# A change to a kernel

A Trainium2 kernel in Tile. Each change is traced through the code before it is run; then its result is given, and at the end why.

## The inputs

The reference program's inputs, by name, type and shape:

~~~text
x: float32 [8, 256, 1024]
ctx_4096: float32 [8, 256, 1024]
mask_BxS2_bf1: bool [8, 256]
L0_xattn_Wq: float32 [1024, 1024]
L0_xattn_Wout: float32 [1024, 1024]
L0_xattn_ln_gamma: float32 [1024]
L0_xattn_ln_beta: float32 [1024]
~~~

## The kernel

This version passes the check below.

~~~python
import math
from contextlib import ExitStack
from functools import partial
import concourse.bass as bass
import concourse.tile as tile
from concourse import mybir
from concourse.bass import ds, ts
from concourse.masks import make_identity
from concourse._compat import with_exitstack
F32 = mybir.dt.float32
U8 = mybir.dt.uint8
AF = mybir.ActivationFunctionType
ALU = mybir.AluOpType
P = 128
HEADS = 32
LN_EPS = 1e-5
MASKED = 3.0e38
NO_SCORE = 1.0e38
@with_exitstack
def xattn_kernel(
    ctx: ExitStack,
    tc: tile.TileContext,
    x: bass.AP,
    kv: bass.AP,
    mask: bass.AP,
    wq_: bass.AP,
    woT: bass.AP,
    gamma: bass.AP,
    beta: bass.AP,
    out: bass.AP,
):
    nc = tc.nc
    B, S, D = x.shape
    T = mask.shape[2]
    HD = D // HEADS
    NC = D // P
    NQ = NC
    NH = P // HD
    NS = S // P
    NT = T // P
    NO = D // 512
    K = 32
    NA = P // K
    NI = T // (2 * K)
    assert NH == 4 and NS == 2 and NT == 2 and S == 256 and T == 256 and NA == 4
    NEG_SCALE = -1.0 / math.sqrt(HD)
    N = B * NQ
    const = ctx.enter_context(tc.tile_pool(name="const", bufs=1))
    xp = ctx.enter_context(tc.tile_pool(name="xp", bufs=2))
    rp = ctx.enter_context(tc.tile_pool(name="rp", bufs=4))
    lnp = ctx.enter_context(tc.tile_pool(name="lnp", bufs=2))
    kp = ctx.enter_context(tc.tile_pool(name="kp", bufs=2))
    vp = ctx.enter_context(tc.tile_pool(name="vp", bufs=2))
    atp = ctx.enter_context(tc.tile_pool(name="atp", bufs=3))
    ep = ctx.enter_context(tc.tile_pool(name="ep", bufs=4))
    ptp = ctx.enter_context(tc.tile_pool(name="ptp", bufs=3))
    asp = ctx.enter_context(tc.tile_pool(name="asp", bufs=2))
    up = ctx.enter_context(tc.tile_pool(name="up", bufs=1))
    sm = ctx.enter_context(tc.tile_pool(name="sm", bufs=8))
    dram = ctx.enter_context(tc.tile_pool(name="dram", bufs=1, space=bass.MemoryType.DRAM))
    PS = bass.MemoryType.PSUM
    ps_s = ctx.enter_context(tc.tile_pool(name="ps_s", bufs=4, space=PS))
    ps_v = ctx.enter_context(tc.tile_pool(name="ps_v", bufs=2, space=PS))
    ps_q = ctx.enter_context(tc.tile_pool(name="ps_q", bufs=1, space=PS))
    ps_o = ctx.enter_context(tc.tile_pool(name="ps_o", bufs=1, space=PS))
    NK = D // P // 2
    ring = const.tile([P, NK, NK, P], F32, tag="ring", name="ring")
    ident = ring[:, 0, 0, :]
    make_identity(nc, ident)
    mhalf = const.tile([P, NS], F32, tag="mhalf", name="mhalf")
    nc.gpsimd.memset(mhalf, -0.5)
    ctx.enter_context(tc.manual_schedule())
    busy = ps_s.tile([P, P], F32, tag="sc", name="busy")
    for _ in range(29):
        nc.tensor.transpose(busy, ident, ident)
    xs, ks, vs, rs = {}, {}, {}, {}
    def load_x(b, s, h=None):
        if b not in xs:
            xs[b] = xp.tile([P, NS, D], F32, tag="x", name=f"x_{b}")
        cols = ds(0, D) if h is None else ts(h, 512)
        nc.sync.dma_start(xs[b][:, s, cols], x[b, ts(s, P), cols])
    def load_k(n):
        b, g = divmod(n, NQ)
        ks[n] = kp.tile([P, 2, T], F32, tag="k", name=f"k_{n}")
        nc.sync.dma_start(
            ks[n], kv[b, g // 2, :, : 2 * T].rearrange("p (g t) -> p g t", g=2)
        )
    def load_v(n):
        b, g = divmod(n, NQ)
        vs[n] = vp.tile([P, NI, P], F32, tag="v", name=f"v_{n}")
        nc.sync.dma_start(
            vs[n],
            kv[b, g // 2, :, ds(2 * T + n % 2 * NI * P, NI * P)].rearrange("p (i v) -> p i v", i=NI),
        )
    def load_res(b, s, h):
        rs[b, s, h] = rp.tile([P, 512], F32, tag="r", name=f"r_{b}_{s}_{h}")
        nc.sync.dma_start(rs[b, s, h], x[b, ts(s, P), ts(h, 512)])
    gam = const.tile([P, NC], F32, tag="gam", name="gam")
    bet = const.tile([P, NC], F32, tag="bet", name="bet")
    gs = const.tile([P, NC], F32, tag="gs", name="gs")
    qa = const.tile([P, NQ, S + 1], F32, tag="qa", name="qa")
    wq = const.tile([P, NC, NC, P], F32, tag="wq", name="wq")
    sums_x = const.tile([P, 2, NK, NA, K], F32, tag="sx", name="sx")
    kept = {
        name: dram.tile([P, NK, NK * P], F32, tag=name, name=f"kept_{name}")
        for name in ("T1", "T3")
    }
    w_t4 = const.tile([P, NK, NK, P], F32, tag="t4", name="t4")
    wo = const.tile([P, 7, NK, 512], F32, tag="wo", name="wo")
    B11, B21, B22, T1, T2, T3, T4 = range(7)
    B12 = T1
    def load_wq(o):
        nc.sync.dma_start(wq[:, o], wq_[o])
    def load_wo(which, pair):
        k, h = {B11: (0, 0), B21: (1, 0), B12: (0, 1), B22: (1, 1)}[which]
        rows = woT[ds((NK * k + 2 * pair) * P, 2 * P), ts(h, 512)]
        nc.sync.dma_start(
            wo[:, which, ts(pair, 2)], rows.rearrange("(c p) q -> p c q", c=2)
        )
    def sum_wo(which, c):
        a, b, op = {
            T3: (B22, B12, ALU.subtract), T2: (T3, B11, ALU.add),
            T4: (B21, T2, ALU.subtract), T1: (B12, B11, ALU.subtract),
        }[which]
        nc.gpsimd.tensor_tensor(wo[:, which, c], wo[:, a, c], wo[:, b, c], op)
    mks = {}
    def load_mask(b):
        mk = sm.tile([P, 2, T], U8, tag="mk", name=f"mk_{b}", bufs=1)
        nc.sync.dma_start(mk, mask[:, b : b + 2].to_broadcast([P, 2, T]))
        mks[b], mks[b + 1] = mk[:, 0], mk[:, 1]
    nc.scalar.dma_start(gam, gamma)
    nc.scalar.dma_start(bet, beta)
    for s in range(NS):
        for h in range(2):
            load_x(0, s, h)
    load_wq(0)
    load_k(0)
    load_mask(0)
    load_x(1, 0)
    load_wq(1)
    load_x(1, 1)
    for o in range(2, 5):
        load_wq(o)
    load_k(2)
    load_v(0)
    load_v(1)
    for o in range(5, 8):
        load_wq(o)
    for which, pair in ((B12, 0), (B22, 0), (B11, 0), (B12, 1), (B22, 1), (B11, 1)):
        load_wo(which, pair)
    xnTs, mvs, rstds = {}, {}, {}
    sts = {}
    def ln_stats(b, s, parts=range(3), later=None):
        if s == 0 and 0 in parts:
            mvs[b] = sm.tile([P, NS, 2], F32, tag="mv", name=f"mv_{b}", bufs=2)
            rstds[b] = sm.tile([P, NS], F32, tag="rstd", name=f"rstd_{b}", bufs=2)
        if 0 in parts:
            sts[b, s] = sm.tile([P, 2, 6], F32, tag="st", name=f"st_{b}_{s}", bufs=2)
        for h in range(2):
            if h in parts:
                nc.vector.bn_stats(sts[b, s][:, h, :], xs[b][:, s, ts(h, 512)])
        if 2 not in parts:
            return
        nc.vector.bn_aggr(mvs[b][:, s, :], sts[b, s].rearrange("p h k -> p (h k)"))
        ve = sm.tile([P, 1], F32, tag="ve", name=f"ve_{b}_{s}", bufs=2)
        nc.vector.tensor_scalar(ve, mvs[b][:, s, 1:2], LN_EPS, None, ALU.add)
        def pow_():
            nc.gpsimd.tensor_tensor(rstds[b][:, s : s + 1], ve, mhalf[:, :1], ALU.pow)
        if later is None:
            pow_()
        else:
            later.append(pow_)
    def ln_norm(b, s, engine):
        if engine is nc.scalar:
            shift = sm.tile([P, 1], F32, tag="shift", name=f"shift_{b}_{s}", bufs=2)
            nc.gpsimd.tensor_scalar(
                shift, mvs[b][:, s, 0:1], rstds[b][:, s : s + 1], -1.0, ALU.mult, ALU.mult
            )
            engine.activation(
                xs[b][:, s, :], xs[b][:, s, :], AF.Identity,
                bias=shift, scale=rstds[b][:, s : s + 1],
            )
            return
        engine.tensor_scalar(
            xs[b][:, s, :], xs[b][:, s, :], mvs[b][:, s, 0:1], rstds[b][:, s : s + 1],
            ALU.subtract, ALU.mult,
        )
    xnT0 = lnp.tile([P, NC, S + 1], F32, tag="xnT", name="xnT_0")
    xnTs[0] = lambda c: xnT0[:, c, :]
    px0 = {}
    def transpose_x0(s):
        for g in range(2):
            px0[s, g] = ps_v.tile([P, NC // 2, P], F32, tag="pv", name=f"px0_{s}_{g}")
            for i in range(NC // 2):
                nc.tensor.transpose(
                    px0[s, g][:, i, :], xs[0][:, s, ts(NC // 2 * g + i, P)], ident
                )
    def copy_x0(s, c, engine):
        to, pt = xnT0[:, c, ts(s, P)], px0[s, c // (NC // 2)][:, c % (NC // 2), :]
        g, b = gam[:, c : c + 1], bet[:, c : c + 1]
        if engine is nc.scalar:
            nc.scalar.activation(to, pt, AF.Identity, bias=b, scale=g)
        else:
            nc.vector.tensor_scalar(to, pt, g, b, ALU.mult, ALU.add)
    def first_q(s, chunks=range(NC)):
        if s == 0:
            pqs[0] = ps_q.tile([P, 512], F32, tag="pq", name="pq_0")
        cols = ds(0, P) if s == 0 else ds(P, P + 1)
        for c in chunks:
            nc.tensor.matmul(
                pqs[0][:, cols], wq[:, 0, c, :], xnT0[:, c, cols],
                start=(c == chunks[0]), stop=(c == chunks[-1]),
            )
        nc.scalar.activation(qa[:, 0, cols], pqs[0][:, cols], AF.Copy, scale=NEG_SCALE)
    xes, px1 = {}, {}
    def transpose_x1(p):
        if p == 0:
            tile_ = lnp.tile([P, NC * (S + 1)], F32, tag="xnT", name="xnT_1")
            px1["to"] = tile_[:, : NC * S].rearrange("p (c t) -> p c t", c=NC)
            xnTs[1] = lambda c: px1["to"][:, c, :]
        pt = px1[p] = ps_v.tile([P, 2, S], F32, tag="pv", name=f"px1_{p}")
        for i in range(2):
            for s in range(NS):
                nc.tensor.transpose(pt[:, i, ts(s, P)], xs[1][:, s, ts(2 * p + i, P)], ident)
    def copy_x1(p):
        nc.scalar.copy(px1["to"][:, ts(p, 2), :], px1.pop(p))
    def blocks_x(b, s):
        if s == 0:
            xes[b] = xp.tile([P, NA, NC, NS, K], F32, tag="x", name=f"xe_{b}")
        nc.vector.transpose(
            xes[b][:, :, :, s, :],
            xs[b][:, s, :].rearrange("p (c q k) -> p q c k", c=NC, q=NA),
        )
    def move_x(b, part):
        if 0 in part:
            tile_ = lnp.tile([P, NC * (S + 1)], F32, tag="xnT", name=f"xnT_{b}")
            xnT = tile_[:, : NC * S].rearrange(
                "p (a c s k) -> p a c s k", a=NA, c=NC, s=NS
            )
            to_move[b] = xnT
            xnTs[b] = lambda c: xnT[:, :, c, :, :]
        for i in part:
            a, q = i % NA, (i + i // NA) % NA
            nc.sync.dma_start(to_move[b][ts(q, K), a], xes[b][ts(a, K), q])
    to_move, pqs = {}, {}
    def make_q(n, second=False, chunks=range(NC)):
        b, o = divmod(n, NQ)
        if chunks[0] == 0:
            if second:
                bank = ps_o.tile([P, 512], F32, tag="po", name=f"pq_{n}")
            else:
                bank = ps_q.tile([P, 512], F32, tag="pq", name=f"pq_{n}")
            pqs[n] = bank[:, : S + 1] if b == 0 else bank[:, :S]
        for c in chunks:
            nc.tensor.matmul(
                pqs[n], wq[:, o, c, :], xnTs[b](c), start=(c == 0), stop=(c == NC - 1),
            )
    def copy_q(n):
        b, o = divmod(n, NQ)
        if b == 0:
            nc.scalar.activation(qa[:, o], pqs.pop(n), AF.Copy, scale=NEG_SCALE)
        elif b == 1:
            nc.scalar.activation(
                qa[:, o, :S], pqs.pop(n), AF.Identity, bias=qa[:, o, S : S + 1],
            )
        else:
            nc.scalar.activation(
                qa[:, o, :S].rearrange("p (s a k) -> p a s k", s=NS, a=NA),
                pqs.pop(n).rearrange("p (a s k) -> p a s k", s=NS, a=NA),
                AF.Identity, bias=qa[:, o, S : S + 1],
            )
    def fold(o):
        nc.gpsimd.tensor_tensor(
            wq[:, o], wq[:, o], gs.unsqueeze(2).to_broadcast([P, NC, P]), ALU.mult
        )
    SPLIT = 3
    SOON, LATE = 0, NK
    W_AT = {"B12": (SOON, 0), "B22": (SOON, NK), "B11": (LATE, 0), "B21": (LATE, NK),
            "T2": (SOON, 0), "T3": (SOON, 0)}
    def weights(name, o):
        if name == "ring":
            return ring[:, o]
        if name == "T4":
            return w_t4[:, o]
        first, k = W_AT[name]
        return wq[:, first + o, ds(k, NK)]
    def sum_wq(to, o):
        to, a, b, op = {
            "T1": ("ring", "B12", "B11", ALU.subtract), "T3": ("T3", "B22", "B12", ALU.subtract),
            "T2": ("T2", "T3", "B11", ALU.add), "T4": ("T4", "B21", "T2", ALU.subtract),
        }[to]
        nc.gpsimd.tensor_tensor(weights(to, o), weights(a, o), weights(b, o), op)
    def keep_wq(name, half):
        pair = ts(half, 2)
        if name == "T1":
            nc.sync.dma_start(kept[name][:, pair], ring[:, pair].rearrange("p o c q -> p o (c q)"))
        else:
            first, k = W_AT[name]
            nc.sync.dma_start(
                kept[name][:, pair].rearrange("p o (c q) -> p o c q", c=NK),
                wq[:, ds(first + 2 * half, 2), ds(k, NK)],
            )
    def load_ring(name, half):
        pair = ts(half, 2)
        nc.sync.dma_start(ring[:, pair].rearrange("p o c q -> p o (c q)"), kept[name][:, pair])
    Q_PRODUCTS = (
        ("S1", "ring", True), ("S4", "B22", False), ("A11", "B11", True), ("S2", "T2", False),
        ("S3", "ring", False), ("A22", "T4", False), ("A12", "B21", True),
    )
    def x_part(b, name):
        if name in ("S1", "S3"):
            return sums_x[:, 0]
        if name == "S2":
            return sums_x[:, 1]
        s, k = {"A11": (0, 0), "A12": (0, 1), "A21": (1, 0), "A22": (1, 1), "S4": (1, 0),
                "P1": (0, 0)}[name]
        return to_move[b][:, :, ts(k, NK), s, :].rearrange("p a c k -> p c a k")
    def sum_x(b, name):
        one, two, op = {
            "S1": ("A21", "A22", ALU.add), "S2": ("S1", "A11", ALU.subtract),
            "S4": ("A12", "S2", ALU.subtract), "S3": ("A22", "S2", ALU.subtract),
        }[name]
        nc.gpsimd.tensor_tensor(x_part(b, name), x_part(b, one), x_part(b, two), op)
    def query_product(b, p):
        name, which, begins = Q_PRODUCTS[p]
        if begins:
            pqs[b] = ps_q.tile([P, NK, P], F32, tag="pq", name=f"pq_{b}_{name}")
        x_ = x_part(b, name)
        for o in range(NK):
            w = weights(which, o)
            for c in range(NK):
                nc.tensor.matmul(
                    pqs[b][:, o, :], w[:, c], x_[:, c], start=begins and o + c == 0,
                    stop=c == NK - 1, skip_group_check=True,
                )
    def copy_product(b, p):
        first, s = ((SOON, 1), (SOON, 0), (LATE, 0), (SOON, 0), (SOON, 1), (LATE, 1), (LATE, 0))[p]
        to = qa[:, first : first + NK, ts(s, P)]
        if p in (0, 1, 2, 5):
            for o in range(NK):
                nc.scalar.activation(
                    x_part(b, "P1")[:, o] if p == 2 else to[:, o],
                    pqs[b][:, o, :].rearrange("p (a k) -> p a k", a=NA) if p == 2 else pqs[b][:, o, :],
                    AF.Identity, bias=qa[:, first + o, S : S + 1],
                )
        elif p == 6:
            nc.vector.tensor_tensor(
                to.rearrange("p o (a k) -> p o a k", a=NA),
                pqs[b].rearrange("p o (a k) -> p o a k", a=NA), x_part(b, "P1"), ALU.add,
            )
        else:
            nc.vector.tensor_tensor(to, pqs[b], to, ALU.add)
    mbs, scs, pTs, pvs, ats, pos = {}, {}, {}, {}, {}, {}
    def mask_bias(b):
        mbs[b] = sm.tile([P, T], F32, tag="mb", name=f"mb_{b}", bufs=1)
        nc.vector.tensor_scalar(mbs[b], mks.pop(b), 1.0, -MASKED, ALU.subtract, ALU.mult)
    def scores(n, part=range(NS)):
        if 0 in part:
            scs[n] = [
                ps_s.tile([P, NS, T], F32, tag="sc", name=f"sc_{n}_{j}") for j in range(NH)
            ]
        for s in part:
            for j in range(NH):
                r = slice(j * HD, (j + 1) * HD)
                nc.tensor.matmul(
                    scs[n][j][:, s, :], qa[r, n % NQ, ts(s, P)], ks[n - n % 2][r, n % 2, :],
                    start=True, stop=True,
                )
    def softmax(*args):
        for _ in softmax_parts(*args):
            pass
    tails = []
    def softmax_parts(n, copies=(), ahead=(), between=(), hooks={}, fill=()):
        fill = list(fill)
        def fill_in():
            if fill:
                fill.pop(0)()
        pss = scs[n]
        pT = pTs[n] = ptp.tile([P, 2, NI, NH, NS, K], F32, tag="pT", name=f"pT_{n}")
        pc = asp.tile([P, NI, NH, NS, K], F32, tag="pc", name=f"pc_{n}")
        es, mns, dens = {}, {}, {}
        def exps(j, part=range(NS)):
            if 0 in part:
                es[j] = ep.tile([P, NS, T], F32, tag="e", name=f"e_{n}_{j}")
                mns[j] = sm.tile([P, NS], F32, tag="mn", name=f"mn_{n}_{j}")
                dens[j] = sm.tile([P, NS], F32, tag="den", name=f"den_{n}_{j}")
            e, mn, den = es[j], mns[j], dens[j]
            for s in part:
                nc.vector.tensor_tensor_reduce(
                    out=e[:, s, :], in0=pss[j][:, s, :], in1=mbs[n // NQ], scale=1.0,
                    scalar=NO_SCORE, op0=ALU.add, op1=ALU.min, accum_out=mn[:, s : s + 1],
                )
                nc.scalar.activation(
                    e[:, s, :], e[:, s, :], AF.Exp, bias=mn[:, s : s + 1], scale=-1.0,
                    accum_out=den[:, s : s + 1],
                )
        def normalize(j):
            rden = sm.tile([P, NS], F32, tag="rden", name=f"rden_{n}_{j}")
            nc.vector.reciprocal(rden, dens[j])
            for s in range(NS):
                nc.gpsimd.tensor_scalar(
                    es[j][:, s, :], es[j][:, s, :], rden[:, s : s + 1], 1.0,
                    ALU.mult, ALU.mult,
                )
        def blocks(j):
            nc.vector.transpose(
                pT[:, :, :, j, :, :].rearrange("p a i s k -> p (a i) s k"),
                es[j].rearrange("p s (b t) -> p b s t", t=K),
            )
        def aside(j):
            nc.scalar.copy(pc[:, :, ts(j, 2)], pT[:, 1, :, ts(j, 2)])
        if n == 0:
            for j in range(NH - 1):
                exps(j, (0,))
            yield
            exps(NH - 1, (0,))
            fill_in()
            yield
            for j in range(NH):
                exps(j, (1,))
            normalize(0)
            fill_in()
        else:
            exps(0)
            while tails:
                tails.pop()()
            late = "p1" in hooks
            if not late:
                for done in list(pvs):
                    copy_at(done)
            exps(1)
            for hook in hooks.get("soon", ()):
                hook()
            exps(2)
            normalize(0)
            for hook in hooks.get("p1", ()):
                hook()
            exps(3)
            if late:
                for done in list(pvs):
                    copy_at(done)
        if n <= NQ:
            for copy in copies:
                copy()
        for hook in hooks.get(0, ()):
            hook()
        normalize(1)
        fill_in()
        blocks(0)
        for hook in hooks.get(1, ()):
            hook()
        normalize(2)
        fill_in()
        blocks(1)
        aside(0)
        normalize(3)
        fill_in()
        blocks(2)
        while fill:
            fill_in()
        if n > NQ:
            for copy in copies:
                copy()
        def tail():
            blocks(3)
            aside(1)
            for r in range(2):
                nc.sync.dma_start(pT[ts(2 * r, K), 1], pT[ts(2 * r + 1, K), 0])
            for load in between:
                load()
            for r in range(2):
                nc.sync.dma_start(pT[ts(2 * r + 1, K), 0], pc[ts(2 * r, K)])
        for load in ahead:
            load()
        if n < NQ or N - NQ < n < N - 1:
            tails.append(tail)
        else:
            tail()
        yield
    def values(n):
        pvs[n] = [
            ps_v.tile([P, 2, NS, K], F32, tag="pv", name=f"pv_{n}_{r}") for r in range(2)
        ]
        pT = pTs.pop(n)
        for i in range(NI):
            for j in range(NH):
                for r in range(2):
                    nc.tensor.matmul(
                        pvs[n][r][j * HD : (j + 1) * HD],
                        vs[n][ts(r, 2 * K), i, ts(j, HD)],
                        pT[ts(r, 2 * K), :, i, j, :, :],
                        start=(i == 0), stop=(i == NI - 1),
                    )
    def copy_at(n):
        b, c = divmod(n, NQ)
        k, c = divmod(c, NK)
        if c == 0:
            ats[b, k] = atp.tile([P, NK, NS, NA, K], F32, tag="at", name=f"at_{b}_{k}")
        for r, pv in enumerate(pvs.pop(n)):
            nc.scalar.copy(
                ats[b, k][:, c, :, ts(r, 2), :], pv.rearrange("p a s k -> p s a k")
            )
    PRODUCTS = (
        ("A11", B11, True), ("A12", B21, False), ("S2", T2, True), ("S3", T3, False),
        ("A22", T4, False), ("S1", T1, True), ("S4", B22, False),
    )
    P1_ASIDE = (0, 2, 3, 4, 5)
    STEPS = ((0, 0, 0), (4, 0, 3), (0, 1, 2), (0, 2, 2), (0, 2, 1), (0, 1, 2), (0, 0, 3), (0, 1, 2),
             (0, 2, 0))
    ENDS = ((0, 0, 2), (0, 0, 5), (0, 0, 5)) + ((0, 0, 4),) * 4 + ((0, 0, 0),)
    ENDS_TO = {2: (0, 0), 3: (0, 1), 4: (1, 1), 5: (1, 0), 6: (1, 1), 7: (0, 1)}
    def steps_of(b):
        if b == B - 2:
            return ENDS
        if b == 0:
            return STEPS[:1] + ((0, 6, 0), (0, 2, 0), (0, 4, 1), (0, 3, 1)) + STEPS[5:]
        return STEPS[:1] + ((0, 7, 0),) + STEPS[2:] if b in P1_ASIDE else STEPS
    assert all(sum(map(sum, steps_of(b))) == len(PRODUCTS) * NK for b in range(B - 1))
    def operand(b, name):
        if name in ("S2", "S1"):
            return s2s[b]
        s, k = {"A11": (0, 0), "A12": (0, 1), "A21": (1, 0), "A22": (1, 1),
                "S3": (1, 0), "S4": (0, 1)}[name]
        return ats[b, k][:, :, s].rearrange("p c a k -> p c (a k)")
    def sum_at(b, name, c=slice(0, NK)):
        if name == "S2" and c.start == 0:
            s2s[b] = up.tile([P, NK, P], F32, tag="s2", name=f"s2_{b}")
        one, two, op = {
            "S3": ("A11", "A21", ALU.subtract), "S2": ("A22", "S3", ALU.subtract),
            "S1": ("S2", "A11", ALU.add), "S4": ("A12", "S2", ALU.subtract),
        }[name]
        nc.gpsimd.tensor_tensor(
            operand(b, name)[:, c], operand(b, one)[:, c], operand(b, two)[:, c], op
        )
    s2s, p1s, p1_pos = {}, {}, {}
    def product_steps(b, steps):
        for step in steps:
            p, c = divmod(step, NK)
            name, which, begins = PRODUCTS[p]
            begins = begins or b in P1_ASIDE and name == "A12"
            po = pos.get(b)
            if b == B - 2 and name in ("A12", "S2"):
                begins = name == "A12"
                if begins and c == 0:
                    po_q[0] = ps_q.tile([P, 512], F32, tag="pq", name=f"po_{b}_{name}")
                po = po_q[0] if begins else po
            elif b in P1_ASIDE and name == "A11":
                if c == 0:
                    p1_pos[b] = ps_q.tile([P, 512], F32, tag="pq", name=f"po_{b}_{name}")
                po = p1_pos[b]
            elif begins and c == 0:
                po = pos[b] = ps_o.tile([P, 512], F32, tag="po", name=f"po_{b}_{name}")
            nc.tensor.matmul(
                po, operand(b, name)[:, c], wo[:, which, c],
                start=begins and c == 0, stop=c == NK - 1,
                skip_group_check=not begins,
            )
    def keep_p1(b):
        p1s[b] = up.tile([P, 512], F32, tag="p1", name=f"p1_{b}")
        nc.scalar.copy(p1s[b], p1_pos.get(b) or pos[b])
    po_q, ends_kept = [None], {}
    def copy_po(b, i):
        if "tile" not in ends_kept:
            tile_ = lnp.tile([P, NC * (S + 1)], F32, tag="xnT", name="ends")
            ends_kept["tile"] = tile_[:, : 4 * 512].rearrange("p (i q) -> p i q", i=4)
        ends_kept[i] = ends_kept["tile"][:, i % 4]
        nc.scalar.copy(ends_kept[i], pos[b])
    def take_po_q(b):
        nc.vector.tensor_tensor(p1s[b], po_q[0], p1s[b], ALU.add)
        ends_kept[2] = p1s[b]
    def add_kept(b, i, s, h):
        r = rs[b, s, h]
        nc.gpsimd.tensor_tensor(r, r, ends_kept[i], ALU.add)
    def send(b, s, h):
        nc.sync.dma_start(out[b, ts(s, P), ts(h, 512)], rs.pop((b, s, h)))
    def add_p1(b, s, h):
        r = rs[b, s, h]
        nc.gpsimd.tensor_tensor(r, r, p1s[b], ALU.add)
    def take(b, s, h):
        r = rs[b, s, h]
        nc.vector.tensor_tensor(r, pos[b], r, ALU.add)
    def store(b, s, h, po=None):
        r = rs.pop((b, s, h))
        nc.vector.tensor_tensor(r, pos[b] if po is None else po, r, ALU.add)
        nc.sync.dma_start(out[b, ts(s, P), ts(h, 512)], r)
    end_sums = {"S1": ring[:, 0], "S2": ring[:, 1], "S4": ring[:, 2]}
    end_p1 = ring[:, 3].rearrange("p c q -> p (c q)")
    def end_operand(name):
        return end_sums[name] if name in end_sums else operand(B - 1, name)
    def end_sum(chunks, engine):
        for name, one, two, op in (
            ("S2", "A22", "S3", ALU.subtract), ("S1", "S2", "A11", ALU.add),
            ("S4", "A12", "S2", ALU.subtract),
        ):
            engine.tensor_tensor(
                end_operand(name)[:, chunks], end_operand(one)[:, chunks],
                end_operand(two)[:, chunks], op,
            )
    def end_steps(po, name, which, chunks, begins=(), cols=slice(0, 512)):
        for c in chunks:
            nc.tensor.matmul(
                po, end_operand(name)[:, c], wo[:, which, c, cols],
                start=c in begins, stop=True, skip_group_check=True,
            )
    def end_add(r, po):
        nc.vector.tensor_tensor(r, po, r, ALU.add)
    START = 3
    new_qs, halves, made = [], {}, START
    for n in range(N):
        k = 0 if n == NQ + 1 else min(1, NQ * SPLIT - made)
        if 1 <= n <= NQ and n % 2 == 0:
            made += 1
        new_qs.append(range(made, made + k))
        made += k
        if 1 <= n <= NQ:
            halves[n] = made if n % 2 else made - 2
    firsts = {NQ * (b - 1) + 2: b for b in range(SPLIT, B)}
    products = {n + p: (b, p) for n, b in firsts.items() for p in range(len(Q_PRODUCTS))}
    assert not any(n in products and new_qs[n] for n in range(N))
    loads, stats, norms, trans, moves, biases, masks = (
        {n: [] for n in range(N)} for _ in range(7)
    )
    for b in range(1, B):
        first = NQ * (b - 1) + 2
        if b == 1:
            when = dict(moves=())
        elif b == 2:
            when = dict(
                loads=(0, 1), stats=(2, 3), norms=(3, 3), trans=(4, 5),
                moves=tuple(5 + (i + 2) // 6 for i in range(16)),
            )
        else:
            when = dict(
                loads=(first - 12, first - 11) if b == SPLIT else (first - 13, first - 12),
                stats=(first - 10, first - 9) if b == SPLIT else (first - 11, first - 9),
                norms=(first - 8, first - 7), trans=(first - 7, first - 6),
                moves=tuple(first - 6 + (i + 2) // 6 for i in range(16)),
            )
        for table, key in (
            (loads, "loads"), (stats, "stats"), (norms, "norms"), (trans, "trans"),
        ):
            for i, n in enumerate(when.get(key, ())):
                assert n < first
                table[n].append((b, i))
        for n in range(N):
            part = [i for i, slot in enumerate(when["moves"]) if slot == n]
            if part:
                assert n < first - 1
                moves[n].append((b, part))
        biases[NQ * b - 2].append(b)
        if b % 2 == 0:
            masks[NQ * b - 7].append(b)
    sums = {n: [] for n in range(N)}
    for n, which, *chunks in (
        (3, T3, 0), (4, T3, 1), (5, T2, 0), (6, T2, 1), (7, T3, 2), (8, T3, 3), (8, T2, 2),
        (9, T2, 3), (10, T4, 0), (11, T4, 1, 2), (12, T4, 3), (12, T1, 0), (13, T1, 1, 2),
        (14, T1, 3),
    ):
        sums[n] += [partial(sum_wo, which, c) for c in chunks]
    for n, which, *chunks in (
        (9, "T1", 0), (14, "T1", 1, 2), (15, "T1", 3), (15, "T3", 0), (16, "T3", 1),
        (17, "T3", 2), (18, "T3", 3), (19, "T2", 0), (20, "T2", 1, 2, 3), (21, "T4", 0, 1), (22, "T4", 2, 3),
    ):
        sums[n] += [partial(sum_wq, which, o) for o in chunks]
    S3_SLOTS = [(b, NQ * b + {0: NQ, 1: NQ - 1}.get(b, NQ - 2)) for b in range(B)]
    away, rings = {n: [] for n in range(N)}, {n: [] for n in range(N)}
    for n, name, half in (
        (15, "T1", 0), (16, "T1", 1), (17, "T3", 0), (19, "T3", 1),
    ):
        away[n].append(partial(keep_wq, name, half))
    for n, b in firsts.items():
        for slots, name in (
            ((n - 3, n - 2), "T1"), ((n, n + 2 if b == SPLIT else n + 1), "T3"),
        ):
            if b > SPLIT or name != "T1":
                for half, slot in enumerate(slots):
                    rings[slot].append(partial(load_ring, name, half))
    ln_stats(0, 0)
    ln_stats(0, 1, (0,))
    ln_norm(0, 0, nc.vector)
    ln_stats(0, 1, (1, 2))
    transpose_x0(0)
    early, late = (0, 1, 2, 3, 6, 7), (4, 5)
    for c in early + late:
        copy_x0(0, c, nc.vector if c > 5 else nc.scalar)
    nc.gpsimd.tensor_copy(xnT0[:, :, S], bet)
    ln_norm(0, 1, nc.vector)
    first_q(0, early + late)
    mask_bias(0)
    transpose_x0(1)
    scores(0, (0,))
    for c in range(NC):
        copy_x0(1, c, nc.scalar if c < NC // 2 else nc.vector)
    first = softmax_parts(0, (partial(copy_q, 1), partial(copy_q, 2)), (), (), {}, [
        partial(ln_stats, 1, 0), partial(ln_stats, 1, 1),
        partial(ln_norm, 1, 0, nc.vector),
    ])
    next(first)
    first_q(1)
    make_q(1, second=True, chunks=range(2))
    next(first)
    scores(0, (1,))
    make_q(1, second=True, chunks=range(2, NC))
    make_q(2)
    for _ in first:
        pass
    ln_norm(1, 1, nc.gpsimd)
    steps, evacuations = {}, {n: [] for n in range(N + 1)}
    for b in range(B - 1):
        done, ends = 0, b == B - 2
        for i, counts in enumerate(steps_of(b)):
            n = NQ * (b + 1) + i
            for place, k in enumerate(counts):
                steps.setdefault((n, place), []).append((b, range(done, done + k)))
                done += k
        for i, *what in (
            ((2, keep_p1), (3, take_po_q), *((i, copy_po, i) for i in range(3, 8))) if ends else
            ((1, keep_p1), *(((2, add_p1, 0, 0),) if b in P1_ASIDE else ()), (2, store, 0, 0), (3, take, 0, 1), (4, take, 1, 1), (6, store, 1, 0),
             (7, store, 1, 1), (8, store, 0, 1))
        ):
            evacuations[NQ * (b + 1) + i].append((what[0], b, *what[1:]))
    def project_steps(n, place):
        for one in steps.get((n, place), ()):
            product_steps(*one)
    EARLY_V = range(NQ, N - NQ + 1)
    for n in range(N):
        b, i = divmod(n - NQ, NQ)
        new_q = new_qs[n]
        between = []
        if n % 2 == 0 and n + 4 < N:
            between.append(partial(load_k, n + 4))
        ahead = [partial(load_v, n)] if n > 1 and n not in EARLY_V else []
        between += rings[n]
        if b >= 0:
            if b == B - 2 and i - 1 in (5, 6):
                between.append(partial(send, b, *ENDS_TO[i - 1]))
            if i < 4:
                between.append(partial(load_res, b, *((0, 0), (0, 1), (1, 1), (1, 0))[i]))
        if n < NQ - 2:
            between += [partial(load_x, *args) for args in loads[n]]
        between += [partial(load_mask, one) for one in masks[n]]
        if n in (3, 4):
            between.append(partial(load_wo, B21, n - 3))
        if n == N - 4:
            again = xp.tile([P, NS, D], F32, tag="x", name="x_again")
            for s in range(NS):
                between.append(partial(nc.sync.dma_start, again[:, s, :], x[B - 1, ts(s, P), :]))
        if n + 1 < N:
            scores(n + 1)
        project_steps(n, 0)
        hooks, now, behind = {}, [], []
        for what, one, *args in evacuations[n]:
            if one == B - 2:
                now.append(partial(what, one, *args))
            else:
                place = 0 if i in (3, 4, 6) or i < 3 and what is not add_p1 else "soon" if i == 2 else 1
                if one not in P1_ASIDE and i in (1, 2):
                    place = "p1" if what is keep_p1 else "soon"
                hooks.setdefault(place, []).append(partial(what, one, *args))
        if n >= 2:
            values(n - 2)
        project_steps(n, 1)
        copies = [partial(copy_q, q) for q in new_q]
        if n in halves and n % 2 == 0:
            make_q(halves[n], second=True, chunks=range(NC // 2, NC))
            copies.insert(0, partial(copy_q, halves[n]))
        for q in new_q:
            make_q(q)
        if n in products:
            query_product(*products[n])
            copies.append(partial(copy_product, *products[n]))
        for one in now:
            one()
        fill = []
        if n < 2:
            transpose_x1(2 * n)
            transpose_x1(2 * n + 1)
            fill = [partial(copy_x1, 2 * n), partial(copy_x1, 2 * n + 1)]
        elif n <= NQ:
            fill = [partial(ln_stats, *args, parts=(i,)) for args in stats[n] for i in range(3)]
            fill += [partial(blocks_x, *args) for args in trans[n]]
        if n + 1 < N:
            softmax(n + 1, copies, ahead, between, hooks, fill)
        else:
            copy_at(n - 2)
            for load in ahead + between:
                load()
        if b >= 0 and i == 1:
            sum_at(b, "S2", *((slice(NK - 1, NK),) if b == B - 2 else ()))
        later = []
        if n > NQ:
            for args in stats[n]:
                ln_stats(*args, later=later)
        for args in norms[n]:
            ln_norm(*args, nc.scalar)
        if n > NQ:
            for args in trans[n]:
                blocks_x(*args)
        if n + 1 in EARLY_V:
            load_v(n + 1)
        for args in moves[n]:
            move_x(*args)
        if n >= NQ - 2:
            for args in loads[n]:
                load_x(*args)
        for one in away[n]:
            one()
        for one in biases[n]:
            mask_bias(one)
        project_steps(n, 2)
        for one, slot in S3_SLOTS:
            if n == slot:
                sum_at(one, "S3")
        if b >= 0:
            for name in {2: ("S4",), 3 if b == B - 2 else 5: ("S1",)}.get(i, ()):
                sum_at(b, name)
            if i == 0 and b == B - 2:
                sum_at(b, "S2", slice(0, NK - 1))
        for slot, name in ((n + 2, "S1"), (n + 2, "S2"), (n + 1, "S4"), (n - 1, "S3")):
            if slot in firsts:
                sum_x(firsts[slot], name)
        if b == B - 2:
            if i > 2:
                add_kept(b, i, *ENDS_TO[i])
        elif b >= 0 and i in (3, 4, 5):
            add_p1(b, *{3: (0, 1), 4: (1, 1), 5: (1, 0)}[i])
        for one in later:
            one()
        if n in halves and n % 2:
            make_q(halves[n], second=True, chunks=range(NC // 2))
        if n == 0:
            nc.gpsimd.tensor_scalar(gs, gam, NEG_SCALE, 1.0, ALU.mult, ALU.mult)
        if n < NQ:
            fold(n)
        for one in sums[n]:
            one()
        if N - NQ + 2 < n < N - 1:
            c = n - (N - NQ + 3)
            if c == 0:
                last = ps_q.tile([P, 512], F32, tag="pq", name="po_last")
            end_steps(last, "A11", B11, (c,), (0,))
    send(B - 2, *ENDS_TO[7])
    add_kept(B - 2, 2, *ENDS_TO[2])
    send(B - 2, *ENDS_TO[2])
    r00, r01, r10, r11 = (again[:, s, ts(h, 512)] for s in range(NS) for h in range(2))
    def end_store(s, h, cols=slice(0, 512)):
        nc.sync.dma_start(
            out[B - 1, ts(s, P), ds(512 * h + cols.start, cols.stop - cols.start)],
            again[:, s, ds(512 * h + cols.start, cols.stop - cols.start)],
        )
    nc.scalar.copy(end_p1, last)
    end_sum(slice(0, 2), nc.gpsimd)
    nc.gpsimd.tensor_tensor(r00, r00, end_p1, ALU.add)
    nc.gpsimd.tensor_tensor(r01, r01, end_p1, ALU.add)
    to_c11, to_c21, to_c22, to_c12 = (
        ps_s.tile([P, 512], F32, tag="sc", name=f"po_end_{i}") for i in range(4)
    )
    for c in range(2):
        end_steps(to_c11, "A12", B21, (c,), (0,))
        end_steps(to_c21, "A22", T4, (c,), (0,))
    values(N - 2)
    copy_at(N - 2)
    end_sum(slice(2, 3), nc.gpsimd)
    end_steps(last, "S3", T3, range(NK))
    end_add(r10, last)
    end_add(r11, last)
    s2t2 = ps_o.tile([P, 512], F32, tag="po", name="po_end_s2")
    end_steps(s2t2, "S2", T2, range(2), (0,))
    values(N - 1)
    copy_at(N - 1)
    end_sum(slice(3, 4), nc.vector)
    first_cols, last_cols = slice(0, 384), slice(384, 512)
    end_steps(to_c22, "S1", T1, range(2), (0,))
    end_steps(s2t2, "S2", T2, (2,))
    for r in (r01, r10, r11):
        end_add(r, s2t2)
    end_steps(to_c22, "S1", T1, (2,))
    end_steps(to_c11, "A12", B21, (2,))
    end_steps(to_c21, "A22", T4, (2,))
    end_steps(to_c22, "S2", T2, (3,))
    end_steps(to_c22, "S1", T1, (3,))
    end_add(r11, to_c22)
    end_store(1, 1)
    end_add(r01, to_c22)
    end_steps(to_c21, "A22", T4, (3,))
    end_steps(to_c21, "S2", T2, (3,))
    end_add(r10, to_c21)
    end_store(1, 0)
    end_steps(to_c11, "A12", B21, (3,))
    end_add(r00, to_c11)
    end_store(0, 0)
    for cols in (first_cols, last_cols):
        po = to_c12[:, cols] if cols.start == 0 else ps_v.tile([P, P], F32, tag="pv", name="po_end")
        end_steps(po, "S4", B22, range(NK), (0,), cols)
        end_add(r01[:, cols], po)
        end_store(0, 1, cols)
def kernel(x, ctx_4096, mask_BxS2_bf1, L0_xattn_Wq, L0_xattn_Wout, L0_xattn_ln_gamma, L0_xattn_ln_beta):
    import numpy as np
    import concourse.bacc as bacc
    from concourse.bass_utils import run_bass_kernel_spmd
    x = np.ascontiguousarray(x)
    v = np.ascontiguousarray(ctx_4096)
    B, T, D = v.shape
    order = np.arange(T).reshape(T // 64, 2, 32).transpose(1, 0, 2).reshape(T)
    keys = v.transpose(0, 2, 1)[:, :, order].reshape(B, D // 256, 2, P, T)
    keys = keys.transpose(0, 1, 3, 2, 4).reshape(B, D // 256, P, 2 * T)
    values = v.reshape(B, T // 64, 64, D // 256, 2, P).transpose(0, 3, 2, 4, 1, 5)
    values = np.tile(values.reshape(B, D // 256, 64, 4 * T), (1, 1, 2, 1))
    arrays = {
        "x": x,
        "kv": np.concatenate([keys, values], axis=3),
        "mask": np.ascontiguousarray(np.asarray(mask_BxS2_bf1)[:, order]).view(np.uint8)[None],
        "wq": np.ascontiguousarray(
            np.asarray(L0_xattn_Wq).reshape(D // P, P, D // P, P).transpose(0, 3, 2, 1)
        ),
        "woT": np.ascontiguousarray(np.asarray(L0_xattn_Wout).T),
        "gamma": np.ascontiguousarray(np.asarray(L0_xattn_ln_gamma).reshape(-1, P).T),
        "beta": np.ascontiguousarray(np.asarray(L0_xattn_ln_beta).reshape(-1, P).T),
    }
    arrays = {f"in_{n}_dram": a for n, a in arrays.items()}
    nc = bacc.Bacc(
        "TRN2", target_bir_lowering=False, num_devices=1, dynamic_dma_scratch_size=1024
    )
    args = [
        nc.dram_tensor(n, a.shape, mybir.dt.from_np(a.dtype), kind="ExternalInput").ap()
        for n, a in arrays.items()
    ]
    args.append(nc.dram_tensor("out_0_dram", x.shape, F32, kind="ExternalOutput").ap())
    with tile.TileContext(nc) as tc:
        xattn_kernel(tc, *args)
    r = run_bass_kernel_spmd(nc, [arrays], core_ids=[0])
    return r.results[0]["out_0_dram"]
~~~

## The check

Each version is built for the chip and then run in the instruction-level simulator with its race detector on. The run must end, and the outputs must be finite and agree with the reference within bounds. A version can fail by a data race, a semaphore race, a deadlock, NaN or inf, wrong values, a read of memory that it has not written, or a refusal by the build. The simulator fills memory that was never written with NaN and refuses most reads of bytes that still belong to an earlier tile. Tile gives a tile its slot at its first write; tiles of one tag take their slots in the order in which the code first writes them, while other ready work may be reordered; a deadlock over slots is found when the kernel is built.

## Change 1, to the kernel above

~~~diff
--- before.py
+++ after.py
@@ -477,8 +477,14 @@
         else:
             tail()
         yield
-    def values(n):
-        pvs[n] = [
+    def values_pair(n):
+        both = [
+            ps_v.tile([P, 2, 2, NS, K], F32, tag="pv", name=f"pv_{n}_{r}") for r in range(2)
+        ]
+        for i in range(2):
+            values(n + i, [tile_[:, i] for tile_ in both])
+    def values(n, to=None):
+        pvs[n] = to or [
             ps_v.tile([P, 2, NS, K], F32, tag="pv", name=f"pv_{n}_{r}") for r in range(2)
         ]
         pT = pTs.pop(n)
@@ -723,6 +729,7 @@
         for one in steps.get((n, place), ()):
             product_steps(*one)
     EARLY_V = range(NQ, N - NQ + 1)
+    PAIRS = [n for n in range(NQ + 3, N - NQ, 2) if n % NQ != 1]
     for n in range(N):
         b, i = divmod(n - NQ, NQ)
         new_q = new_qs[n]
@@ -757,7 +764,9 @@
                 if one not in P1_ASIDE and i in (1, 2):
                     place = "p1" if what is keep_p1 else "soon"
                 hooks.setdefault(place, []).append(partial(what, one, *args))
-        if n >= 2:
+        if n in PAIRS:
+            values_pair(n - 2)
+        elif n >= 2 and n - 1 not in PAIRS:
             values(n - 2)
         project_steps(n, 1)
         copies = [partial(copy_q, q) for q in new_q]
@@ -812,7 +821,7 @@
             if n == slot:
                 sum_at(one, "S3")
         if b >= 0:
-            for name in {2: ("S4",), 3 if b == B - 2 else 5: ("S1",)}.get(i, ()):
+            for name in {2: ("S4",), 3 if b == B - 2 else 4: ("S1",)}.get(i, ()):
                 sum_at(b, name)
             if i == 0 and b == B - 2:
                 sum_at(b, "S2", slice(0, NK - 1))
~~~

### Trace

1. Hunks in order.
   - `values_pair(n)`: two tiles `[P, 2, 2, NS, K]` from `ps_v` (tag "pv", names `pv_{n}_{r}`), and two calls of `values` on the halves `tile_[:, i]`.
   - `values(n, to=None)`: takes given PSUM views instead of allocating.
   - `PAIRS`: odd n from NQ+3 to below N-NQ, without n % NQ == 1.
   - Main loop: a pair at n in PAIRS, nothing at the n after it, otherwise `values(n - 2)`.
   - `sum_at(b, "S1")` moves from i = 5 to i = 4, except for b = B-2.

2. Sizes. D = 1024 gives HD = 32, NQ = NC = 8, NI = 4, NK = 4, NH = 4. The pair tile is 2·2·2·32 = 256 fp32 = 1024 B per partition. That is within one 2 KiB bank, and `px0` already uses 2 KiB under this tag. Banks stay 4 + 2 + 1 + 1 = 8.

3. Is every value made exactly once? n = 10 makes 8 (9 is not in PAIRS). n = 11 makes 9 and 10; 12 is skipped. n = 13 makes 11 and 12; 14 is skipped. n = 15 makes 13 and 14; 16 is skipped. n = 17 makes 15 and n = 18 makes 16, since 17 is not in PAIRS. n = 19 makes 17 and 18. At the end, n = N-9 (n % 8 = 7) makes N-11 and N-10, N-8 is skipped, and N-7 makes N-9. No gap and no double `pTs.pop`. The even iteration's work moves one iteration earlier, and nothing moves later.

4. Are the inputs of `values(n - 1)` there at iteration n? `pTs[n-1]` comes from `softmax(n - 1)`, called at iteration n-2. For 8 <= n-1 <= N-8 its tail runs directly, so both DMA pairs into pT are issued there. `vs[n-1]` comes from `load_v(n + 1)` at iteration n-2. For n = 11, v_10 is loaded at iteration 9. The names exist and the writers are traced before the reads.

5. Can `vp` (2 slots) close a cycle? v_n, n odd, is issued at iteration n-1 and takes the slot of v_{n-2}, freed by the pair at iteration n. Later sync DMAs queue behind it. The pair needs v_{n-1} and the tail DMAs of pT_{n-1}, both issued at iteration n-2 and so ahead of that blocked load. v_{n-1} takes the slot of v_{n-3}, which is read by the pair at n-2 (or, for n = 11, v_8 at iteration 10, earlier in PE order). The tail of pT_{n-1} stands behind `load_v(n - 2)`, which waits for values(n-4) at PE iteration n-2, also earlier. The PE work ahead of the pair (`scores(n+1)`) uses k_{n+1}, loaded at n-3. No cycle.

6. Among the other loads inside that tail: `load_res` at i = 1 or 3 waits for stores traced in earlier iterations (i = 8 of the block before, i.e. i = 0, or i = 6). `load_ring` at i = 3 waits for the S1 query product at i = 2. All are older than the pair that needs the tail.

7. Do the two values in one bank damage each other's accumulation? In `values` each quadrant j runs i = 0..3 with `start=(i == 0)`, and all groups stop before the second call begins. The second call's start clears written bits of bank × quadrant but, as the Trainium skill's PSUM page states, not data, and the first half accumulates no further. `scores` has the same form: s = 0 finished, then s = 1 started in that bank, both read afterwards.

8. Row tiles: r = 0 reads partitions 0–63, r = 1 reads 64–127. Unordered writes from these two row tiles to one quadrant of one bank would collide, but `tile_` is distinct for each r, so each row tile keeps its own bank. The pair shares a bank across n, not across r.

9. PSUM readers. `for done in list(pvs): copy_at(done)` in `softmax(n + 1)` takes both entries in insertion order. Both reads are traced after all matmuls of the pair, and Tile orders same-bank accesses of a tensor. The next pv tiles are written only after both copies. Shapes: `tile_[:, i]` is `[P, 2, NS, K]`, the matmul view is `[32, 2, NS, K]` against rhs `[64, 2, NS, K]`, and `pv.rearrange("p a s k -> p s a k")` still has four dims.

10. `atp` has 3 slots, in order at(0,0), at(0,1), at(1,0), at(1,1), and so on. at(b+1,1) takes the slot of at(b,0). Its first write is chunk 8(b+1)+4, formerly copied at i = 6, now at i = 5. Who reads at(b,0) late? S1 = S2 + A11 was summed at i = 5 after the softmax. ACT's copy would then precede that read, a possible cycle: the copy waits for gpsimd's S1, which is behind gpsimd's normalizes of the same softmax, whose later exps are behind the copy on ACT. The move to i = 4 places S1 before that softmax, which closes this.

11. Remaining readers of at(b,0) on PE are the products A11 (steps 0–3) and S3 (12–15). With STEPS: i = 1 ends at 6; i = 2 does 7, then 8, 9; i = 3 does 10, 11, then 12, 13; i = 4 does 14, 15, then 16. P1_ASIDE's `(0, 7, 0)` has the same totals. For b = 0: i = 1 does 0–5, i = 2 does 6, 7, i = 3 does 8–11 and 12, i = 4 does 13–15 and 16. All S3 steps are traced by i = 4, before the copy at i = 5.

12. S1 overwrites S2 in `s2s[b]`. Readers of S2: product steps 8–11 finish at i = 3 in both tables, and `sum_at(b, "S4")` runs at i = 2. S1 at i = 4 follows them. S1's product is steps 20–23, from i = 6. The order is right and Tile records the WAR.

13. Last blocks. b = B-3 has pairs at i = 3, 5, 7, with S1 at 4 and at(B-2,1) first written at 5. b = B-2 has n >= N-8, no pairs, and S1 still at i = 3 by the conditional. at(b+1,0) is first written at i = 2 by unpaired values(8(b+1)), as before.

14. The chunks' consumers: S3 of batch b >= 2 at 8b+6 needs chunk 3, made at 8b+5. Batch 1's at 15 needs chunk 11, made at 13. S2 at i = 1 needs chunk 7, made unpaired at i = 1. `pT` has 3 slots, and reads now finish no later than before.

15. Weighing: no fault found. The riskiest new access is the first write of at(b+1,1) at i = 5 over at(b,0), closed by `else 4: ("S1",)` and by the S3 steps ending at i = 4. The second is bank sharing, closed by the complete groups of step 7. The forecast is that it passes.

Verdict before the run: it passes the check (chance of passing: 91 in 100).

### Result

The version passed the check. It also gave the right result on a Trainium2 chip.

## Why change 1 passed

A near version deadlocked:

~~~text
DeadlockException: Deadlock detected!
Tile at_1_1_2122 (needed by I-2123, InstTensorCopy from kernel.py::506) is waiting for a slot of tag 'at' of pool 'atp' (bufs=3); all of that tag's slots are held by at_0_0_633, at_0_1_1161, at_1_0_1695.
Tile pq_20_2201 (needed by I-2202, InstMatmult from kernel.py::255) is waiting for a slot of tag 'pq' of pool 'ps_q' (bufs=1); all of that tag's slots are held by pq_19_2102.
If the tiles on a line above must be live at the same time, raise bufs= for their tag or give some of them another tag.
  line 938, in kernel: with tile.TileContext(nc) as tc:
~~~

From that version to this one:

~~~diff
--- before.py
+++ after.py
@@ -822,5 +822,5 @@
                 sum_at(one, "S3")
         if b >= 0:
-            for name in {2: ("S4",), 3 if b == B - 2 else 5: ("S1",)}.get(i, ()):
+            for name in {2: ("S4",), 3 if b == B - 2 else 4: ("S1",)}.get(i, ()):
                 sum_at(b, name)
             if i == 0 and b == B - 2:
~~~

The pair at n = 13 makes values 11 and 12, so `copy_at(12)` runs inside softmax(14), at i = 5 of block 0. Chunk 12 is the first write of at_1_1. `atp` has three slots, and the message shows them held by at_0_0, at_0_1 and at_1_0, so at_1_1 needs at_0_0 released.

With S1 at i = 5, `"S1": ("S2", "A11", ALU.add)` still had to read at_0_0, and that sum is written after softmax(14). The code then closes a cycle. The copy on ScalarE waits for S1 on GpSimd. S1 stands behind that softmax's normalizes. `normalize(1)` to `normalize(3)` need `exps(1)` to `exps(3)`, whose activations stand behind the copy. The message names the at_1_1 wait. The pq_20 wait on pq_19 is likely a consequence, since the copy that frees pq_19 is later on ScalarE.

The entry `else 4: ("S1",)` places the last GpSimd read of at_0_0 one iteration before the copy. The other readers on PE, product steps 0–3 and 12–15, are issued by i = 4. S1 may overwrite S2 there because steps 8–11 end at i = 3 and S4 is summed at i = 2.

The deciding rule, from the code and the message: under `manual_schedule`, every reader of the old tile must be able to run before the instruction that needs its slot.

The trace in hindsight. The forecast was right. Step 10 decided it: it found at(b+1,1) taking the slot of at(b,0), derived the ScalarE and GpSimd cycle for S1 at i = 5, and closed it with the move to i = 4. The near version's message confirms the slot dependence. Steps 11 and 12 covered the remaining readers of at(b,0) on PE and the readers of S2, and their counts hold. No step's conclusion is found false. Step 5 names only n = 11 as the case with no pair at n-2, but every later pair with n % 8 = 3 is such a case too: for n = 19, v_18 takes the slot of v_16, which the single `values(16)` reads at iteration 18, still earlier in PE order. The simulator pass and the correct chip result settle the doubts of steps 5 to 9 over the `vp` slots, the loads in the tail and the shared bank for this version.

To carry over. When batching moves a tile's first write an iteration earlier, list every reader of the tile whose slot it takes, on each engine, and check that none is queued behind work that waits for that write.
